# A change to a kernel

A Trainium2 kernel in Tile. Each change is traced through the code before it is run; then its result is given, and at the end why.

## The inputs

From the reference program:

~~~python
kernel_name = 'mk_seq_preln_d2_jaxref_r4_53f6dd'
~~~

The reference program's inputs, by name, type and shape:

~~~text
L0_attn_x: float32 [4, 1024, 256]
L0_attn_ln_w: float32 [256]
L0_attn_ln_b: float32 [256]
L0_attn_Wi: float32 [64, 256]
L0_attn_bi: float32 [64]
L0_attn_Wf: float32 [64, 256]
L0_attn_bf: float32 [64]
L0_attn_Wz: float32 [64, 256]
L0_attn_bz: float32 [64]
L0_attn_Wo: float32 [64, 256]
L0_attn_bo: float32 [64]
L0_attn_Wp: float32 [256, 64]
L0_attn_bp: float32 [256]
L0_ffn_w12: float32 [8, 1024, 256]
L0_ffn_w3: float32 [8, 256, 512]
L0_ffn_gate_w: float32 [8, 256]
L1_attn_Q: float32 [64, 256, 16]
L1_attn_K: float32 [64, 256, 16]
L1_attn_V: float32 [64, 256, 16]
L1_attn_W: float32 [256, 64, 16]
L1_ffn_gate_w: bfloat16 [32, 256]
L1_ffn_bias: float32 [32]
L1_ffn_W1: bfloat16 [32, 256, 128]
L1_ffn_W3: bfloat16 [32, 256, 128]
L1_ffn_W2: bfloat16 [32, 128, 256]
L1_ffn_sw1: bfloat16 [128, 256]
L1_ffn_sw3: bfloat16 [128, 256]
L1_ffn_sw2: bfloat16 [256, 128]
~~~

## The kernel

This version passes the check below. Parts that the changes do not touch are left out, as marked.

~~~python
from contextlib import ExitStack
import concourse.bass as bass
import concourse.tile as tile
from concourse import mybir
from concourse._compat import with_exitstack
from concourse.masks import make_identity
F32 = mybir.dt.float32
BF16 = mybir.dt.bfloat16
I32 = mybir.dt.int32
AF = mybir.ActivationFunctionType
ALU = mybir.AluOpType
AX = mybir.AxisListType
# ... lines 13 to 15 left out
B, S, D = 4, 1024, 256
NC_ = D // P
NT = S // P
# ... lines 19 to 23 left out
NQ_A = -(-(B * S - E0 * (P - 1)) // P)
NQ_1 = (B * S + E0 * (P - 1)) // P
NQT = (B * S * K0 + E0 * (P - 1)) // P
NH, DH = 16, 64
E1, I1, K1 = 32, 128, 4
CAP = 2 * (2 * 512) * K1 // E1
# ... lines 30 to 60 left out
):
# ... lines 62 to 71 left out
    for pr in range(B // 2):
        for hf in range(2):
            for b in (2 * pr, 2 * pr + 1):
                half = slice(hf * NT // 2, (hf + 1) * NT // 2)
                nc.sync.dma_start(out=x[b][:, half, :D], in_=x_view[b][:, half, :])
# ... lines 77 to 88 left out
    def rstd(pool, var, name):
        r = pool.tile([P, NT], F32, name=f"r_{name}", tag="ln_r")
        nc.scalar.activation(r, var, AF.Sqrt, bias=eps_t)
        nc.vector.reciprocal(r, r)
        return r
    def ln_stats(pool, b, name):
        mv = pool.tile([P, NT, 2], F32, name=f"mv_{name}", tag="ln_mv")
        for i in range(NT):
            st = pool.tile([P, 6], F32, name=f"st_{name}_{i}", tag="ln_st")
            nc.vector.bn_stats(st, x[b][:, i, :D])
            nc.vector.bn_aggr(mv[:, i, :], st)
        return mv, rstd(pool, mv[:, :, 1], name)
    def normalized_T(pool, ps_pool, ps_tag, b, mv, r, name, evacuate, keep=None, bufs=None):
        for g in range(NT // 4):
# ... lines 103 to 106 left out
            for q in range(4):
                i = 4 * g + q
                xn = pool.tile([P, D], F32, name=f"xn_{name}_{i}", tag="ln_xn", bufs=bufs)
                nc.vector.tensor_scalar(
                    xn, x[b][:, i, :D], mv[:, i, 0:1], r[:, i : i + 1], ALU.subtract, ALU.mult
                )
                if keep is not None:
# ... lines 114 to 121 left out
    def l3_prepare(b, sm, ps, tag, bufs):
        nm = f"l3_{b}"
        mv, r = ln_stats(sm, b, nm)
        xT = xtp.tile([P, NC_, S], F32, name=f"l3_xT{b}", tag="xT")
        normalized_T(
            sm, ps, tag, b, mv, r, nm,
            lambda c, t0, pt: nc.vector.tensor_copy(xT[:, c, t0 : t0 + 512], pt), bufs=bufs,
# ... lines 129 to 136 left out
    with ExitStack() as ph:
        wff = ph.enter_context(tc.tile_pool(name="w_ffn", bufs=1))
        rt = ph.enter_context(tc.tile_pool(name="l2_route", bufs=1))
        mid = ph.enter_context(tc.tile_pool(name="l2_mid", bufs=2))
        sm = ph.enter_context(tc.tile_pool(name="l2_small", bufs=2))
        ps_t = ph.enter_context(tc.tile_pool(name="l2_pst", bufs=2, space=PSUM))
        ps_h = ph.enter_context(tc.tile_pool(name="l2_psh", bufs=1, space=PSUM))
# ... lines 144 to 149 left out
        HS = S // 2
        units0 = [(pr, hf) for pr in range(B // 2) for hf in range(2)]
# ... lines 152 to 185 left out
        slots = rt.tile([P, TT, E0], F32, name="slots0")
# ... lines 187 to 191 left out
        def scatter(idx, src):
# ... lines 193 to 196 left out
            for before in sent[-LAG + 1 :]:
                tc.declare_no_dep(i, before, reason="different rows")
# ... lines 199 to 201 left out
        def stats(u, name):
            pr, hf = units0[u]
# ... lines 204 to 207 left out
            half = slice(hf * HT0, (hf + 1) * HT0)
            return [x[2 * pr + par][:, half, D + 1] for par in range(2)]
        def rstd0(var, out, name):
            for par in range(2):
                r = sm.tile([P, HT0], F32, name=f"r_{name}_{par}", tag="r", bufs=4)
                nc.scalar.activation(r, var[par], AF.Sqrt, bias=eps_t)
                nc.vector.reciprocal(out[par], r)
        def transposed(u, name, evacuate):
            tiles = tiles_of(u)
            for par in range(2):
                xns = []
                for b, i in tiles[par * HT0 : (par + 1) * HT0]:
                    xn = sm.tile([P, D + 2], F32, name=f"xn_{name}_{b}_{i}", tag="xn", bufs=4)[:, :D]
                    nc.vector.tensor_scalar(
                        xn, x[b][:, i, :D], x[b][:, i, D : D + 1], x[b][:, i, D + 1 : D + 2],
                        ALU.subtract, ALU.mult,
                    )
                    xns.append(xn)
                for c in range(NC_):
                    pt = ps_t.tile([P, HS], F32, name=f"pt_{name}_{par}_{c}", tag="t")
                    for q in range(HT0):
                        nc.tensor.transpose(
                            pt[:, q * P : (q + 1) * P], xns[q][:, c * P : (c + 1) * P], ident
                        )
                    evacuate(c, par, pt)
        carry = {}
        def tiles_of(u):
            pr, hf = units0[u]
            return [(2 * pr + par, hf * HT0 + q) for par in range(2) for q in range(HT0)]
        def l1_unit(u):
            pr, hf = units0[u]
# ... lines 239 to 250 left out
            transposed(
                u, nm,
                lambda c, par, pt: nc.scalar.activation(
                    xT[:, par, c, :], pt, AF.Identity,
                    bias=lnwb_t[:, c, 1:2], scale=lnwb_t[:, c, 0:1],
                ),
            )
            for par in range(2):
                xs = x[2 * pr + par][:, hf * HT0 : (hf + 1) * HT0, :D]
                nc.vector.tensor_tensor(
                    xs, xs, bp_t.unsqueeze(1).to_broadcast([P, HT0, D]), ALU.add
# ... lines 262 to 265 left out
            for g in (1, 0, 2, 3):
# ... lines 267 to 274 left out
                if g < 2:
                    nc.vector.tensor_scalar(gates[g], pg, bias, -20.0, ALU.add, ALU.max)
                    nc.vector.tensor_scalar_min(gates[g], gates[g], 20.0)
                else:
                    nc.scalar.activation(
                        gates[g], pg, AF.Tanh if g == 2 else AF.Sigmoid, bias=bias
# ... lines 281 to 285 left out
            if hf == 0:
# ... lines 287 to 291 left out
            nc.vector.tensor_tensor_scan(m[:, 1:], lf, li, m0, ALU.add, ALU.max)
            nc.vector.tensor_add(lf, lf, m[:, :HS])
            nc.vector.tensor_sub(lf, lf, m[:, 1:])
            nc.scalar.activation(lf, lf, AF.Exp)
            nc.vector.tensor_sub(li, li, m[:, 1:])
            nc.scalar.activation(li, li, AF.Exp)
            nc.vector.tensor_mul(z, z, li)
            nc.vector.tensor_tensor_scan(cst, lf, z, c0, ALU.mult, ALU.add)
# ... lines 300 to 302 left out
            nc.scalar.activation(cst, cst, AF.Tanh)
            nc.vector.tensor_mul(o, o, cst)
            for q in range(0, HT0, 2):
# ... lines 306 to 315 left out
                for par in range(2):
                    i = hf * HT0 + q
                    xs = x[2 * pr + par][:, i : i + 2, :D]
                    nc.vector.tensor_add(xs, xs, pos_[par])
        def l2_route(u):
# ... lines 321 to 325 left out
            transposed(u, nm, lambda c, par, pt: nc.scalar.copy(xT[:, par, c, :], pt))
# ... lines 327 to 373 left out
            nc.scalar.activation(pr, pr, AF.Exp)
            nc.vector.tensor_mul(pr, pr, msk)
            den = sm.tile([P, NU], F32, name=f"den_{u}", tag="den")
            nc.vector.tensor_reduce(den, pr, AX.X, ALU.add)
            nc.vector.reciprocal(den, den)
            nc.vector.tensor_mul(pr, pr, den.unsqueeze(2).to_broadcast([P, NU, E0]))
            for k in range(K0):
# ... lines 381 to 385 left out
                nc.vector.tensor_reduce(prob[:, k, ts], pk, AX.X, ALU.add)
# ... lines 387 to 390 left out
        def l2_count(pn, op, name):
            n = 2 * NU + 1 if op == ALU.is_le else 4 * NU
            first = 1 if op == ALU.is_le else 0
            more = sm.tile([P, D + 2], F32, name=f"more_{name}", tag="xn", bufs=4)
            more = more[:, : E0 * (n - first)].rearrange("p (e n) -> p e n", e=E0)
            nc.vector.tensor_tensor(
                more, whole[:, first:n].unsqueeze(1).to_broadcast([P, E0, n - first]),
# ... lines 398 to 400 left out
            nc.vector.tensor_reduce(cnt, more, AX.X, ALU.add)
            return cnt
        def l2_cum(cnt, name):
            n = cnt.shape[-1]
            cum = rt.tile([P, n], F32, name=f"cum_{name}")
            nc.vector.tensor_tensor_scan(cum, ones[:, :n], cnt, 0.0, ALU.mult, ALU.add)
            return cum
        def l2_shift(cum, cnt, start, base, name):
            sh = rt.tile([P, E0], F32, name=f"shift_{name}")
            nc.vector.tensor_sub(sh, cum, cnt)
            if start is not None:
                nc.vector.tensor_sub(sh, sh, start)
            nc.vector.tensor_scalar(sh, sh, float(P), float(P * base), ALU.mult, ALU.add)
            return sh
        def l2_tiles(cum, shifts, base, skip, n, name):
# ... lines 416 to 431 left out
            for w in range(2):
# ... lines 433 to 437 left out
                nc.vector.tensor_reduce(f, prod, AX.X, ALU.add)
# ... lines 439 to 441 left out
                else:
                    off = rt.tile([P, n], F32, name=f"off_{name}")
                    nc.vector.tensor_scalar(
                        off, past[:, :, ns * E0 - 1], -1.0, float(-P), ALU.add, ALU.mult
                    )
                    pos = rt.tile([P, n], F32, name=f"tile_pos_{name}")
                    nc.vector.tensor_scalar(pos, tile_no[:, skip : skip + n], float(base), None, ALU.add)
                    nc.vector.tensor_mul(off, off, pos)
                    nc.vector.tensor_add(f, f, off)
                    nc.vector.tensor_scalar(
                        i, f, val[:, 1, 0:1], -1.0, ALU.add, ALU.add
# ... lines 453 to 455 left out
        def l2_back(ts, n, shifts, bounds, name):
# ... lines 457 to 462 left out
            for j, bound in enumerate(bounds):
                lim = rt.tile([P, E0], F32, name=f"lim_{name}_{j}")
                nc.vector.scalar_tensor_tensor(lim, bound, float(P), base1, ALU.mult, ALU.add)
# ... lines 466 to 472 left out
            for k in range(K0):
# ... lines 474 to 479 left out
                nc.vector.tensor_reduce(back[:, k, :], g, AX.X, ALU.add)
# ... lines 481 to 483 left out
        def l2_load(t, src, n):
# ... lines 485 to 490 left out
            for later in sent[n:]:
                tc.declare_no_dep(i, later, reason="rows of the second pair")
            for before in sent[n - LAG : n]:
                wait_for(i, before.name, "rows of the queue")
            return xg
        def l2_rows_T(t, xg, bank):
            nc.vector.tensor_scalar(
                xg[:, :D], xg[:, :D], xg[:, D : D + 1], xg[:, D + 1 :], ALU.subtract, ALU.mult
            )
            pt = bank[:, 0].rearrange("p (c m) -> p c m", c=NC_)
            for c in range(NC_):
                nc.tensor.transpose(pt[:, c, :], xg[:, c * P : (c + 1) * P], ident)
            xgT = mid.tile([P, NC_, P], F32, name=f"xgT0_{t}", tag="xgT", bufs=3)
            nc.vector.tensor_copy(xgT, pt)
            return xgT
        pace = [None]
        def l2_hidden(t, xgT, src):
# ... lines 508 to 514 left out
            for k, pt in enumerate((ph1, ph2)):
                for c in range(NC_):
                    nc.tensor.matmul(
                        pt, xgT[:, c, :], w[:, c, k * H0 : (k + 1) * H0],
                        start=(c == 0), stop=(c == NC_ - 1),
                    )
            hid = mid.tile([P, H0], F32, name=f"hid0_{t}", tag="hid")
            pace[0] = nc.scalar.activation(hid, ph1, AF.Silu).ins
            nc.vector.tensor_mul(hid, hid, ph2)
            return hid, e
        def l2_hidden_T(t, hid):
            pt = ps_h.tile([P, H0 // P, P], F32, name=f"phT_{t}", tag="ht")
            for c in range(H0 // P):
                nc.tensor.transpose(pt[:, c, :], hid[:, c * P : (c + 1) * P], ident)
            hidT = mid.tile([P, H0 // P, P], F32, name=f"hidT_{t}", tag="hidT")
            nc.scalar.copy(hidT, pt)
# ... lines 531 to 564 left out
                        py = late[0].tile([P, D], F32, name=f"py_{t}", tag="py")
# ... lines 566 to 569 left out
        def l2_take(u, n, back_i, col, rows, behind_inst, pool, tag):
# ... lines 571 to 583 left out
            def add():
                for k in range(K0):
                    nc.vector.scalar_tensor_tensor(
                        x[b][:, i, :D], ygs[k], prob[:, k, u * NU + n : u * NU + n + 1],
                        x[b][:, i, :D], ALU.mult, ALU.add,
                    )
            return add
# ... lines 591 to 597 left out
        pn1 = l2_lengths(1, "half")
        fullA = l2_count(pn1, ALU.is_le, "whole")
        cnt1 = l2_count(pn1, ALU.is_lt, "half")
# ... lines 601 to 603 left out
        done = rt.tile([P, E0], F32, name="done")
        nc.vector.tensor_sub(done, fullA, cumA)
        nc.vector.tensor_scalar(done, done, float(NQ_A), 0.0, ALU.add, ALU.max)
        nc.vector.tensor_tensor(done, done, fullA, ALU.min)
        seg = rt.tile([P, 2 * E0], F32, name="seg")
        nc.vector.tensor_sub(seg[:, :E0], cnt1, done)
        cumB1 = l2_cum(seg[:, :E0], "B1")
        shB1 = l2_shift(cumB1, seg[:, :E0], done, NQ_A, "B1")
        back1 = l2_back(slice(0, 2 * NU), 2 * NU, [shA, shB1], [done], "1")
# ... lines 613 to 629 left out
        half = (NQT - NQ_A) // 2
        listed.append(l2_tiles(cumB, [shB1, shB2], NQ_A, 0, half, "B"))
        listed.append(l2_tiles(cumB, [shB1, shB2], NQ_A, half, NQT - NQ_A - half, "C"))
        back2 = l2_back(slice(2 * NU, 4 * NU), 2 * NU, [shA, shB1, shB2], [done, cnt1], "2")
# ... lines 634 to 644 left out
        tiles = [
            (exp_i[0:1, j : j + 1], src_i[0:1, j : j + 1], n)
            for (exp_i, src_i), n in zip(listed, (nsent1, len(sent), len(sent)))
            for j in range(exp_i.shape[-1])
        ]
        with tc.manual_schedule(engines={mybir.EngineType.PE}):
            l2_experts(tiles, behind)
        later = [
            (lambda inst, pool, u=u, n=n: l2_take(u, n, back2, (u - 2) * NU, NQT, inst, pool, "ln_xn"))
            for u, n in in_sequence(2)
        ]
    l4 = ctx.enter_context(tc.tile_pool(name="l4", bufs=1, side="right"))
    l4s = ctx.enter_context(tc.tile_pool(name="l4_small", bufs=1, side="right"))
# ... lines 658 to 675 left out
    slot1 = l4_iota("slot1", E1, CAP, 1, 0)
    slot_no = l4_iota("slot_no", NSLOT // P, P, 1, 1)
    choice = l4_iota("choice", K1, 1, -FAR, 0)
    tok4 = l4_iota("tok4", TT, K1 * P, 0, K1)
    for b in range(B):
        nc.vector.tensor_copy(x[b][:, :, XP - 1], tok4[:, b * NT : (b + 1) * NT])
    zeros1 = l4s.tile([P, 512], F32, name="zeros1", tag="shid", bufs=2)[:, :XP]
    nc.gpsimd.memset(zeros1, 0.0)
    xs_rows = xs_d.rearrange("(g p j) w -> g p j w", p=P, j=8)
    for g in range(NSLOT // (8 * P)):
        nc.sync.dma_start(out=xs_rows[g], in_=zeros1.unsqueeze(1).to_broadcast([P, 8, XP]))
    yt_rows = yt_d.rearrange("(t p k) d -> t p k d", p=P, k=K1)
    for t in range(TT):
        nc.sync.dma_start(out=yt_rows[t], in_=zeros1[:, :D].unsqueeze(1).to_broadcast([P, K1, D]))
    gates1 = l4.tile([P, TT, K1], F32, name="gates1")
    class Scatters:
        LAG = 8
        def __init__(self, out, bound):
            self.out, self.bound, self.sent = out, bound, []
        def __call__(self, idx, src):
            i = nc.gpsimd.indirect_dma_start(
                out=self.out, out_offset=bass.IndirectOffsetOnAxis(ap=idx, axis=0),
                in_=src, in_offset=None, bounds_check=self.bound, oob_is_err=False,
            ).ins
            for before in self.sent[-self.LAG + 1 :]:
                tc.declare_no_dep(i, before, reason="different rows")
            if len(self.sent) >= self.LAG:
                wait_for(i, self.sent[-self.LAG].name, "lag")
            self.sent.append(i)
        def wait(self, i):
            for before in self.sent[-self.LAG :]:
                wait_for(i, before.name, "rows")
    to_slots = Scatters(xs_d, NSLOT - 1)
    to_tokens = Scatters(yt_d, B * S * K1 - 1)
    runs1 = []
    hid1 = {}
    def rstd_pieces(var, name):
        n = var.shape[-1]
        v = l4s.tile([P, NT], F32, name=f"v_{name}", tag="rs_v")[:, :n]
        nc.vector.tensor_scalar(v, var, EPS, None, ALU.add)
        e = l4s.tile([P, NT], I32, name=f"e_{name}", tag="rs_e")[:, :n]
        nc.vector.tensor_scalar(e, v.bitcast(I32), 1, None, ALU.logical_shift_right)
        y = l4s.tile([P, NT], I32, name=f"y_{name}", tag="rs_y")[:, :n]
        nc.vector.tensor_scalar(y, e, -1.0, float(0x5F3759DF), ALU.mult, ALU.add)
# ... lines 720 to 725 stand in the diff
            nc.vector.tensor_mul(var if k == 3 else y, y, t)
    def mm2(out, lhsT, rhs, start, stop):
        for par in range(2):
            r = slice(par * DH, (par + 1) * DH)
            nc.tensor.matmul(out[r], lhsT[:, r], rhs, start=start, stop=stop)
    def l4_route(b, h, sm, ps, tag):
        nm = f"l4_{b}_{h}"
        HT = NT // 2
        half = slice(h * HT, (h + 1) * HT)
        for i in range(h * HT, (h + 1) * HT):
# ... lines 736 to 744 stand in the diff
            nc.vector.tensor_scalar(
                xn, x[b][:, i, :D], x[b][:, i, D : D + 1], x[b][:, i, D + 1 : D + 2],
# ... lines 747 to 752 stand in the diff
            pt = ps.tile([P, 512], F32, name=f"pt_{nm}_{c}", tag=tag)
            for q in range(HT):
                nc.tensor.transpose(
                    pt[:, q * P : (q + 1) * P], xns[q][:, c * P : (c + 1) * P], ident
                )
            yield "post"
            nc.scalar.copy(xT[:, c, :], pt)
        yield "pe"
        pl = ps.tile([P, HT, E1], F32, name=f"pl_{nm}", tag=tag)
        for q in range(HT):
            for c in range(NC_):
                mm2(
                    pl[:, q, :], xT[:, c, q * P : (q + 1) * P], gate1_t[:, c, :],
                    c == 0, c == NC_ - 1,
                )
# ... lines 768 to 775 stand in the diff
            selx[:, :, :E1], score, bias1_t.unsqueeze(1).to_broadcast([P, HT, E1])
        )
        top = l4s.tile([P, HT, 8], F32, name=f"top_{nm}", tag="top1")
        for q in range(HT):
            nc.vector.max(top[:, q, :], selx[:, q, :E1])
        nc.vector.memset(top[:, :, K1:], LOWEST)
        yield "dve"
        rep = l4s.tile([P, HT, E1 + 8], F32, name=f"rep_{nm}", tag="rep1")
        for q in range(HT):
# ... lines 785 to 790 stand in the diff
        else:
            nc.vector.memset(run[:, 0, :], 0.0)
        runs1.append(run)
        for q in range(HT):
            nc.vector.tensor_add(run[:, q + 1, :], run[:, q, :], mask[:, q, :])
        yield "pe"
        pp = ps.tile([P, HT, E1], F32, name=f"pos_{nm}", tag=tag)
        for par in range(2):
            r = slice(par * DH, (par + 1) * DH)
            nc.tensor.matmul(pp[r], lower[:, r], mask, start=True, stop=False)
            nc.tensor.matmul(pp[r], ones[:, r], run[:, :HT, :], start=False, stop=True)
        yield "post"
        slot = l4s.tile([P, HT, E1], F32, name=f"slot_{nm}", tag="slot1")
# ... lines 804 to 814 stand in the diff
        nc.vector.tensor_add(none, none, srt)
        row = l4s.tile([P, HT, K1], I32, name=f"row_{nm}", tag="row1")
        nc.vector.tensor_scalar(row, none, 1.0, None, ALU.subtract)
        for q in range(HT):
            for k in range(K1):
                to_slots(row[:, q, k : k + 1], x[b][:, h * HT + q, :XP])
        hid = l4s.tile([P, 512], F32, name=f"sh_{nm}", tag="shid", bufs=2)
        for w in (sw1_t, sw3_t):
            yield "pe"
            pt = ps.tile([P, 512], F32, name=f"s{0 if w is sw1_t else 1}_{nm}", tag=tag)
            for c in range(NC_):
# ... lines 826 to 835 stand in the diff
        nc.vector.tensor_mul(score, score, mask)
        nc.vector.tensor_reduce(gsum, score, AX.X, ALU.add)
        nc.vector.tensor_scalar_max(gsum, gsum, 1e-12)
# ... lines 839 to 844 stand in the diff
            )
            nc.vector.tensor_mul(eq, eq, score)
            nc.vector.tensor_reduce(
                gates1[:, b * NT + h * HT : b * NT + (h + 1) * HT, k], eq, AX.X, ALU.add
            )
    def l4_shared(b, h, ps, tag):
        hid = hid1.pop((b, h))
        for th in range(2):
            yield "pe"
            py = ps.tile([P, 2, D], F32, name=f"sy_{b}_{h}_{th}", tag=tag)
            for tq in range(2):
                t = 2 * th + tq
                mm2(py[:, tq, :], hid[:, t * P : (t + 1) * P], sw2_t, True, True)
            yield "post"
            i = h * (NT // 2) + 2 * th
            nc.vector.tensor_add(x[b][:, i : i + 2, :D], py, x[b][:, i : i + 2, :D])
    def l3_prepare_pieces(b, sm, ps, tag):
        nm = f"l3_{b}"
        mv = sm.tile([P, NT, 2], F32, name=f"mv_{nm}", tag="ln_mv", bufs=1)
        for i in range(NT):
# ... lines 865 to 873 stand in the diff
            for i in range(4 * g, 4 * g + 4):
                xn = sm.tile([P, D], F32, name=f"xn_{nm}_{i}", tag="ln_xn", bufs=4)
                nc.vector.tensor_scalar(
# ... lines 877 to 882 stand in the diff
                for q in range(4):
                    nc.tensor.transpose(
                        pt[:, q * P : (q + 1) * P], xns[q][:, c * P : (c + 1) * P], ident
                    )
                yield "post"
                nc.vector.tensor_copy(xT[:, c, g * 512 : (g + 1) * 512], pt)
        xTs[b] = xT
    def drain(pieces):
        for _ in pieces:
            pass
    with ExitStack() as ph:
        wat = ph.enter_context(tc.tile_pool(name="w_att", bufs=1))
        sm = ph.enter_context(tc.tile_pool(name="l3_small", bufs=3))
        mid = ph.enter_context(tc.tile_pool(name="l3_mid", bufs=2))
        ps_s = ph.enter_context(tc.tile_pool(name="l3_pss", bufs=4, space=PSUM))
        ps_t = ph.enter_context(tc.tile_pool(name="l3_pst", bufs=2, space=PSUM))
        ps_a = ph.enter_context(tc.tile_pool(name="l3_psa", bufs=1, space=PSUM))
        ps_p = ph.enter_context(tc.tile_pool(name="l3_psp", bufs=1, space=PSUM))
        NP = NH // 2
        HT = NT // 2
        ident_b = wat.tile([P, P], BF16, name="ident_b")
        nc.vector.tensor_copy(ident_b, ident)
        mask = wat.tile([P, HT * P], F32, name="mask_a")
        nc.gpsimd.memset(mask, 0.0)
        nc.gpsimd.affine_select(
            out=mask[:, 3 * P :], in_=mask[:, 3 * P :], compare_op=ALU.is_ge, fill=-MASKED, base=0,
            pattern=[[-1, P]], channel_multiplier=1,
        )
        NW = NT * 6
        sel_i = sm.tile([NW, NT, 2, 3], I32, name="sel_i", tag="sel_i", bufs=1)
        nc.gpsimd.iota(sel_i, pattern=[[6, NT], [1, 2], [2, 3]], base=0, channel_multiplier=-1)
        sel_z = sm.tile([NW, NT, 2, 3], F32, name="sel_z", tag="sel_z", bufs=1)
        nc.vector.tensor_scalar(sel_z, sel_i, 0.0, None, ALU.is_equal)
        sel_r = sm.tile([NW, NT, 2], F32, name="sel_r", tag="sel_r", bufs=1)
        nc.vector.tensor_reduce(sel_r, sel_z, AX.X, ALU.add)
        sel = wat.tile([NW, NT, 2, DH], BF16, name="sel")
        nc.vector.tensor_copy(sel, sel_r.unsqueeze(3).to_broadcast([NW, NT, 2, DH]))
        wq_t = wat.tile([P, NC_, NH * DH], F32, name="wq_t")
        wk_t = wat.tile([P, NC_, NH * DH], F32, name="wk_t")
        wv_t = wat.tile([P, NC_, NH * DH], F32, name="wv_t")
        for cols in (slice(0, P), slice(P, NH * DH)):
            for w, src in ((wq_t, w_q), (wk_t, w_k), (wv_t, w_v)):
                nc.sync.dma_start(out=w[:, :, cols], in_=src[:, :, cols])
# ... lines 926 to 928 left out
        GROUPS = [(0, 1), (2, 3), (4,), (5,), (6,), (7,)]
        NG = len(GROUPS)
        units = [(b, p, g) for b in range(B) for p in range(NP) for g in range(NG)]
        NU3 = len(units)
        def parts(u):
            tiles = GROUPS[units[u][2]]
# ... lines 935 to 937 left out
        def queries(b, p, hf, keys):
            nm, w, to, scale = ("k", wk_t, ks, 1.0) if keys else ("q", wq_t, qs, -1.0 / 256.0)
            cols = slice(hf * 512, hf * 512 + 512)
            held = {}
            def pe():
                held[0] = pp = ps_p.tile([P, 512], F32, name=f"p{nm}_{b}_{p}_{hf}", tag="p")
                for c in range(NC_):
                    mm2(
                        pp, w[:, c, p * P : (p + 1) * P], xTs[b][:, c, cols], c == 0, c == NC_ - 1
                    )
            def post():
                if hf == 0:
                    to[b, p] = mid.tile([P, S], F32, name=f"{nm}_{b}_{p}", tag=nm)
                nc.scalar.mul(to[b, p][:, cols], held[0], scale)
            return pe, post
        def values(b, p, hf):
            held = {}
            def pe():
                held[0] = pv = ps_p.tile([P, HT, P], F32, name=f"pv_{b}_{p}_{hf}", tag="p")
                for q in range(HT):
                    i = hf * HT + q
                    for c in range(NC_):
                        mm2(
                            pv[:, q, :], xTs[b][:, c, i * P : (i + 1) * P],
                            wv_t[:, c, p * P : (p + 1) * P], c == 0, c == NC_ - 1,
                        )
            def post():
                if hf == 0:
                    vs[b, p] = mid.tile([P, NT, P], F32, name=f"v_{b}_{p}", tag="v")
                nc.vector.tensor_copy(vs[b, p][:, hf * HT : (hf + 1) * HT, :], held[0])
            return pe, post
        wbs, wTs = {}, {}
        def norm_parts(b, p):
# ... lines 971 to 974 left out
            nc.vector.reciprocal(w, l[:, :, 0, :])
# ... lines 976 to 980 left out
        def norm_T(b, p):
            held = {}
            def pe():
                held[0] = pw = ps_p.tile([NW, P], BF16, name=f"pw_{b}_{p}", tag="p")
                nc.tensor.transpose(pw, wbs[0].rearrange("p i a b -> p (i a b)"), ident_b)
            def post():
                wTs[0] = wT = sm.tile([NW, P], BF16, name=f"wT_{b}_{p}", tag="wT", bufs=1)
                nc.vector.tensor_copy(wT, held[0])
            return pe, post
        def norm(b, p, hf):
            held = {}
            def pe():
                held[0] = pb = ps_p.tile([P, HT, P], F32, name=f"pb_{b}_{p}_{hf}", tag="p")
                for q in range(HT):
                    nc.tensor.matmul(
                        pb[:, q, :], sel[:, hf * HT + q].rearrange("k a m -> k (a m)"), wTs[0],
                        start=True, stop=True,
                    )
            def post():
                y = ys[b, p][:, hf * 512 : (hf + 1) * 512]
                nc.vector.tensor_mul(y, y, held[0].rearrange("p q m -> p (q m)"))
            return pe, post
        def l3_out(b, ps, tag):
            y = [ys.pop((b, p)) for p in range(NP)]
            for i in range(NT):
                yield "pe"
# ... lines 1007 to 1009 left out
                yield "post"
                nc.vector.scalar_tensor_tensor(
                    x[b][:, i, :D], po, 0.0625, x[b][:, i, :D], ALU.mult, ALU.add
                )
        sps, ms, pes, pts, pTs, pas = {}, {}, {}, {}, {}, {}
        def scores(u, k):
            b, p, g = units[u]
            i, kc = parts(u)[k]
            n = width(i, kc)
            for par in range(2):
                rows = slice(par * DH, (par + 1) * DH)
                t = ps_s.tile([P, 512], F32, name=f"ps_{b}_{p}_{i}_{kc}_{par}", tag="s")
                nc.tensor.matmul(
                    t[:, :n], qs[b, p][rows, i * P : (i + 1) * P],
                    ks[b, p][rows, kc * 512 : kc * 512 + n], start=True, stop=True,
                )
                sps[u, k, par] = t
        def minimum(u, k, par):
            b, p, g = units[u]
            i, kc = parts(u)[k]
            n = width(i, kc)
            t = sps[u, k, par]
            if (u, i, par) not in ms:
                ms[u, i, par] = sm.tile([P, 2], F32, name=f"nm_{b}_{p}_{i}_{par}", tag="nm", bufs=8)
            m = ms[u, i, par]
            if kc < i // HT:
                nc.vector.tensor_reduce(m[:, 0:1], t, AX.X, ALU.min)
            else:
                nc.vector.tensor_tensor_reduce(
                    out=t[:, :n], in0=t[:, :n], in1=mask[:, 512 - n :], scale=1.0,
                    scalar=-LOWEST if kc == 0 else m[:, 0:1], op0=ALU.add, op1=ALU.min,
                    accum_out=m[:, 1:2],
                )
        def exps(u, k, par):
            b, p, g = units[u]
            i, kc = parts(u)[k]
            n = width(i, kc)
            pes[u, k, par] = pe = sm.tile(
                [P, 512], F32, name=f"pe_{b}_{p}_{i}_{kc}_{par}", tag="pe", bufs=8
            )
            inst = nc.scalar.activation(
                pe[:, :n], sps.pop((u, k, par))[:, :n], AF.Exp, bias=ms[u, i, par][:, 1:2],
                scale=-1.0, accum_out=ls[b, p][:, i, kc, par : par + 1],
            )
            if kc == i // HT:
                ms.pop((u, i, par))
            return inst.ins
        def transposes(u, k):
            b, p, g = units[u]
# ... lines 1059 to 1073 left out
        def transposed_out(u, k):
            b, p, g = units[u]
            tiles = GROUPS[g]
# ... lines 1077 to 1089 left out
        def weighted(u, blocks):
            b, p, g = units[u]
            tiles = GROUPS[g]
            i0, nb = tiles[0], tiles[-1] + 1
            hf = i0 // HT
            if blocks[0] == 0 and i0 % HT == 0:
                pas[0] = ps_a.tile([P, 512], F32, name=f"pa_{b}_{p}_{hf}", tag="a")
            for j in blocks:
                a = max(j - i0, 0)
                cols = slice((i0 + a) % HT * P, (tiles[-1] % HT + 1) * P)
                for par in range(2):
                    rows = slice(par * DH, (par + 1) * DH)
                    nc.tensor.matmul(
                        pas[0][rows, cols], vs[b, p][:, j, rows], pTs[u][:, j, par, a * P :],
                        start=(j == 0), stop=(j == nb - 1),
                    )
        def weighted_out(u):
            b, p, g = units[u]
            tiles = GROUPS[g]
            hf = tiles[0] // HT
            pTs.pop(u)
            if tiles[-1] % HT == HT - 1:
                if hf == 0:
                    ys[b, p] = mid.tile([P, S], F32, name=f"y_{b}_{p}", tag="y", bufs=NP + 2)
                nc.scalar.copy(ys[b, p][:, hf * 512 : (hf + 1) * 512], pas[0])
        class Beside:
            def __init__(self):
                self.jobs, self.job, self.next = [], None, None
            def step(self):
                if self.job is None:
                    if not self.jobs:
                        return
                    self.job = self.jobs.pop(0)
                try:
                    self.next = next(self.job)
                except StopIteration:
                    self.job = self.next = None
            def piece(self):
                if self.next != "pe":
                    return None
                return self.step, self.step
            def tick(self):
                if self.next in (None, "dve"):
                    self.step()
        beside = Beside()
        for what in range(2):
            for hf in range(2):
                for f in queries(0, 0, hf, what == 1):
                    f()
        for hf in range(2):
            for f in values(0, 0, hf):
                f()
# ... lines 1142 to 1148 stand in the diff
                pair, g = divmod(s, NG)
                b, p = divmod(pair, NP)
                here, before = (b, p), divmod(pair - 1, NP)
                ahead = divmod(pair + 1, NP)
                if g == 2 and p == 0 and 0 < b < B:
                    beside.jobs.append(l3_out(b - 1, ps_p, "p"))
                if (g, p) == ((2, 0) if b else (0, 4)) and b + 1 < B:
                    beside.jobs.append(l3_prepare_pieces(b + 1, sm, ps_p, "p"))
                if g == 2 and p == 0 and 0 < b < B:
                    beside.jobs += [l4_route(b - 1, h, sm, ps_p, "p") for h in range(2)]
                    beside.jobs += [l4_shared(b - 1, h, ps_p, "p") for h in range(2)]
# ... lines 1160 to 1176 stand in the diff
                def matmuls(k):
                    piece = side[k]
                    if piece == "beside":
                        piece = beside.piece()
                    if piece is not None:
                        piece[0]()
                        pending.append(piece[1])
                def readers():
                    while pending:
# ... lines 1186 to 1231 stand in the diff
                    added.append(later[s - 1](inst, sm))
            while pending:
                pending.pop(0)()
        with tc.manual_schedule():
            run_steps()
        while beside.jobs or beside.job is not None:
            beside.step()
        drain(l3_out(B - 1, ps_s, "s"))
        for h in range(2):
            drain(l4_route(B - 1, h, sm, ps_t, "t"))
    taken.close()
    with ExitStack() as ph:
        wmo = ph.enter_context(tc.tile_pool(name="w_moe", bufs=3))
        mid = ph.enter_context(tc.tile_pool(name="l4_mid", bufs=2))
        ps_t = ph.enter_context(tc.tile_pool(name="l4_pst", bufs=2, space=PSUM))
        ps_h = ph.enter_context(tc.tile_pool(name="l4_psh", bufs=2, space=PSUM))
        ps_y = ph.enter_context(tc.tile_pool(name="l4_psy", bufs=2, space=PSUM))
        def l4_weights(g):
            es = slice(8 * g, 8 * g + 8)
            tiles = []
            for nm, src, shape in (
                ("w1", e_w1, [P, 8, NC_, I1]), ("w3", e_w3, [P, 8, NC_, I1]), ("w2", e_w2, [P, 8, D])
            ):
                w = wmo.tile(shape, F32, name=f"{nm}_g{g}", tag=f"{nm}_g")
                nc.gpsimd.dma_start(out=w, in_=src[:, es])
                tiles.append(w)
            return tiles
        ew = {g: l4_weights(g) for g in range(3)}
        xs_view = xs_d.rearrange("(e c p) w -> e p c w", c=CAP // P, p=P)
        def l4_load(e):
            xg = mid.tile([P, 2, XP], F32, name=f"xg_{e}", tag="xg", bufs=4)
            to_slots.wait(nc.sync.dma_start(out=xg, in_=xs_view[e]).ins)
            return xg
        def l4_rows_T(e, xg):
            for s in range(2):
                nc.vector.tensor_scalar(
                    xg[:, s, :D], xg[:, s, :D], xg[:, s, D : D + 1], xg[:, s, D + 1 : D + 2],
                    ALU.subtract, ALU.mult,
                )
            eq = mid.tile([P, 2, K1], F32, name=f"heq_{e}", tag="heq")
            nc.vector.tensor_tensor(
                eq, xg[:, :, D + 2 : D + 2 + K1],
                slot_no[:, 2 * e : 2 * e + 2].unsqueeze(2).to_broadcast([P, 2, K1]), ALU.is_equal,
            )
            nc.vector.tensor_mul(eq, eq, choice.unsqueeze(1).to_broadcast([P, 2, K1]))
            to = mid.tile([P, 2], F32, name=f"to_{e}", tag="to")
            nc.vector.tensor_reduce(to, eq, AX.X, ALU.add)
            to_i = mid.tile([P, 2], I32, name=f"to_i_{e}", tag="to_i", bufs=4)
            nc.vector.scalar_tensor_tensor(to_i, to, float(FAR), xg[:, :, XP - 1], ALU.add, ALU.add)
            pt = ps_t.tile([P, NC_, CAP], F32, name=f"ptg_{e}", tag="t")
            for c in range(NC_):
                for s in range(2):
                    nc.tensor.transpose(
                        pt[:, c, s * P : (s + 1) * P], xg[:, s, c * P : (c + 1) * P], ident
                    )
            xgT = mid.tile([P, NC_, CAP], F32, name=f"xgT_{e}", tag="xgT")
            nc.scalar.copy(xgT, pt)
            return xgT, to_i
        def l4_hidden(e, xgT):
# ... lines 1291 to 1298 left out
            hid = mid.tile([P, CAP], F32, name=f"eh_{e}", tag="ehid")
            nc.scalar.activation(hid, p1, AF.Silu)
            nc.vector.tensor_mul(hid, hid, p3)
            return hid
        def l4_out(e, hid, to_i):
            py = ps_y.tile([P, 2, D], F32, name=f"ey_{e}", tag="y")
            for s in range(2):
                nc.tensor.matmul(
                    py[:, s, :], hid[:, s * P : (s + 1) * P], ew[e // 8][2][:, e % 8, :],
# ... lines 1308 to 1331 left out
        for t in range(TT):
# ... lines 1333 to 1337 left out
            for k in range(K1):
                nc.vector.scalar_tensor_tensor(
                    x[b][:, i, :D], yg[:, k, :], gates1[:, t, k : k + 1], x[b][:, i, :D],
                    ALU.mult, ALU.add,
# ... lines 1342 to 1373 left out
def kernel(**inputs):
    import concourse.bacc as bacc
    from concourse.bass_utils import run_bass_kernel_spmd
# ... lines 1377 to 1387 left out
~~~

## The check

Each version is built for the chip and then run in the instruction-level simulator with its race detector on. The run must end, and the outputs must be finite and agree with the reference within bounds. A version can fail by a data race, a semaphore race, a deadlock, NaN or inf, wrong values, a read of memory that it has not written, or a refusal by the build. The simulator fills memory that was never written with NaN and refuses most reads of bytes that still belong to an earlier tile. Tile gives a tile its slot at its first write; tiles of one tag take their slots in the order in which the code first writes them, while other ready work may be reordered; a deadlock over slots is found when the kernel is built.

## Change 1, to the kernel above

~~~diff
--- before.py
+++ after.py
@@ -720,6 +720,8 @@
         y = y.bitcast(F32)
         t = l4s.tile([P, NT], F32, name=f"t_{name}", tag="rs_t")[:, :n]
         for k in range(4):
+            if k % 2 == 0:
+                yield "dve"
             nc.vector.tensor_mul(t, y, y)
             nc.vector.tensor_mul(t, t, v)
             nc.vector.tensor_scalar(t, t, -0.5, 1.5, ALU.mult, ALU.add)
@@ -736,9 +738,8 @@
             st = l4s.tile([P, 6], F32, name=f"st_{nm}_{i}", tag="st1")
             nc.vector.bn_stats(st, x[b][:, i, :D])
             nc.vector.bn_aggr(x[b][:, i, D : D + 2], st)
-            if i % 2:
-                yield "dve"
-        rstd_pieces(x[b][:, half, D + 1], nm)
+            yield "dve"
+        yield from rstd_pieces(x[b][:, half, D + 1], nm)
         xns = []
         for i in range(h * HT, (h + 1) * HT):
             xn = sm.tile([P, D], F32, name=f"xn_{nm}_{i}", tag="ln_xn", bufs=4)
@@ -747,6 +748,8 @@
                 ALU.subtract, ALU.mult,
             )
             xns.append(xn)
+            if i % 2:
+                yield "dve"
         xT = l4s.tile([P, NC_, 512], F32, name=f"xT_{nm}", tag="xT1")
         for c in range(NC_):
             yield "pe"
@@ -768,8 +771,10 @@
         yield "post"
         score = l4s.tile([P, HT, E1], F32, name=f"score_{nm}", tag="score")
         nc.scalar.activation(score, pl, AF.Exp, scale=-1.0)
+        yield "dve"
         nc.vector.tensor_scalar(score, score, 1.0, None, ALU.add)
         nc.vector.reciprocal(score, score)
+        yield "dve"
         selx = l4s.tile([P, HT, E1 + 8], F32, name=f"selx_{nm}", tag="selx")
         nc.vector.memset(selx[:, :, E1:], LOWEST)
         nc.vector.tensor_add(
@@ -785,6 +790,7 @@
             nc.vector.match_replace(rep[:, q, :], top[:, q, :], selx[:, q, :], LOWEST)
         mask = l4s.tile([P, HT, E1], F32, name=f"mask_{nm}", tag="mask1")
         nc.vector.tensor_scalar(mask, rep[:, :, :E1], LOWEST, None, ALU.is_equal)
+        yield "dve"
         run = l4s.tile([P, HT + 1, E1], F32, name=f"run_{nm}", tag="run1", bufs=2)
         if runs1:
             nc.vector.tensor_copy(run[:, 0, :], runs1[-1][:, HT, :])
@@ -804,11 +810,13 @@
         nc.vector.tensor_add(slot, pp, slot1.unsqueeze(1).to_broadcast([P, HT, E1]))
         free = l4s.tile([P, HT, E1], F32, name=f"free_{nm}", tag="free1")
         nc.vector.scalar_tensor_tensor(free, pp, float(CAP), mask, ALU.is_lt, ALU.mult)
+        yield "dve"
         nc.vector.tensor_mul(slot, slot, free)
         srt = l4s.tile([P, HT, 8], F32, name=f"srt_{nm}", tag="srt1")
         for q in range(HT):
             nc.vector.max(srt[:, q, :], slot[:, q, :])
         srt = srt[:, :, :K1]
+        yield "dve"
         nc.vector.tensor_copy(x[b][:, half, D + 2 : D + 2 + K1], srt)
         none = l4s.tile([P, HT, K1], F32, name=f"none_{nm}", tag="none1")
         nc.vector.tensor_scalar(none, srt, 0.0, float(NSLOT + 1), ALU.is_equal, ALU.mult)
@@ -826,10 +834,10 @@
                 mm2(pt, w[:, c, :], xT[:, c, :], c == 0, c == NC_ - 1)
             yield "post"
             if w is sw1_t:
-                nc.scalar.activation(hid, pt, AF.Exp, scale=-1.0)
-                nc.vector.tensor_scalar(hid, hid, 1.0, None, ALU.add)
-                nc.vector.reciprocal(hid, hid)
-            nc.vector.tensor_mul(hid, hid, pt)
+                nc.scalar.activation(hid, pt, AF.Tanh, scale=0.5)
+                nc.vector.scalar_tensor_tensor(hid, hid, 1.0, pt, ALU.add, ALU.mult)
+            else:
+                nc.vector.scalar_tensor_tensor(hid, pt, 0.5, hid, ALU.mult, ALU.mult)
         hid1[b, h] = hid
         yield "dve"
         gsum = l4s.tile([P, HT], F32, name=f"gsum_{nm}", tag="gsum1")
@@ -839,6 +847,7 @@
         nc.vector.reciprocal(gsum, gsum)
         nc.vector.tensor_mul(score, score, gsum.unsqueeze(2).to_broadcast([P, HT, E1]))
         for k in range(K1):
+            yield "dve"
             eq = l4s.tile([P, HT, E1], F32, name=f"eq_{nm}_{k}", tag="eq1")
             nc.vector.tensor_tensor(
                 eq, slot, srt[:, :, k : k + 1].to_broadcast([P, HT, E1]), ALU.is_equal
@@ -865,9 +874,8 @@
             st = sm.tile([P, 6], F32, name=f"st_{nm}_{i}", tag="ln_st", bufs=1)
             nc.vector.bn_stats(st, x[b][:, i, :D])
             nc.vector.bn_aggr(mv[:, i, :], st)
-            if i % 2:
-                yield "dve"
-        rstd_pieces(mv[:, :, 1], nm)
+            yield "dve"
+        yield from rstd_pieces(mv[:, :, 1], nm)
         xT = xtp.tile([P, NC_, S], F32, name=f"l3_xT{b}", tag="xT")
         for g in range(NT // 4):
             xns = []
@@ -877,6 +885,8 @@
                     xn, x[b][:, i, :D], mv[:, i, 0:1], mv[:, i, 1:2], ALU.subtract, ALU.mult
                 )
                 xns.append(xn)
+                if i % 2:
+                    yield "dve"
             for c in range(NC_):
                 yield "pe"
                 pt = ps.tile([P, 512], F32, name=f"pt_{nm}_{g}_{c}", tag=tag)
@@ -1142,7 +1152,7 @@
         def run_steps():
             added, pending = [], []
             inst = None
-            for s in range(NU3 + 2):
+            for s in range(NU3 + 3):
                 su = s if s < NU3 else None
                 tu = s - 1 if 1 <= s <= NU3 else None
                 vu = s - 2 if s >= 2 else None
@@ -1160,17 +1170,18 @@
                 side = []
                 more = ahead[0] < B
                 if g == 0:
-                    side = ["beside", "beside", norm_T(*before) if pair else None]
+                    side = ["beside", "beside"]
                 elif g == 1:
-                    side = ["beside"] * 3
-                    if pair:
-                        side[0], side[2] = (norm(*before, hf) for hf in range(2))
+                    side = [norm_T(*before), norm(*before, 0), "beside"] if pair else ["beside"] * 2
                 elif g == 2:
-                    side = [queries(*ahead, 0, False) if more else None, "beside"]
+                    side = [
+                        norm(*before, 1) if pair else None,
+                        queries(*ahead, 0, False) if more else None, "beside",
+                    ]
                 elif g == 3:
-                    side = [queries(*ahead, 1, False), queries(*ahead, 0, True)] if more else []
+                    side = [queries(*ahead, 1, False), queries(*ahead, 0, True), "beside"] if more else []
                 elif g == 4:
-                    side = [queries(*ahead, 1, True), values(*ahead, 0)] if more else []
+                    side = [queries(*ahead, 1, True), values(*ahead, 0), "beside"] if more else []
                 else:
                     side = [values(*ahead, 1) if more else None, "beside"]
                 side += [None] * (3 - len(side))
@@ -1186,46 +1197,40 @@
                         pending.pop(0)()
                 if tu is not None:
                     transposes(tu, 0)
-                readers()
-                if tu is not None:
                     transposed_out(tu, 0)
                 if su is not None:
                     if g == 0:
                         ls[here] = sm.tile([P, NT, 2, 2], F32, name=f"l_{b}_{p}", tag="l")
                     scores(su, 0)
+                    scores(su, 1)
                 if tu is not None:
                     transposes(tu, 1)
                 if su is not None:
-                    scores(su, 1)
-                    minimum(su, 0, 0)
-                    minimum(su, 1, 0)
+                    for par in range(2):
+                        minimum(su, 0, par)
+                        minimum(su, 1, par)
+                    exps(su, 0, 0)
+                    exps(su, 1, 0)
                 if tu is not None:
                     transposed_out(tu, 1)
-                if su is not None:
-                    exps(su, 0, 0)
-                    exps(su, 1, 0)
-                    minimum(su, 0, 1)
-                    minimum(su, 1, 1)
-                matmuls(0)
-                nb = GROUPS[units[vu][2]][-1] + 1 if vu is not None else 0
-                cut = nb // 2 if side[2] is not None else nb
-                if cut:
-                    weighted(vu, range(cut))
-                readers()
-                if su is not None:
-                    exps(su, 0, 1)
-                    inst = exps(su, 1, 1)
+                nb = GROUPS[units[vu][2]][-1] + 1 if vu is not None and vu < NU3 else 0
+                cuts = [-(-nb // 2), nb, nb] if side[2] is None else [-(-nb // 3), -(-2 * nb // 3), nb]
+                done = 0
+                for k in range(3):
+                    matmuls(k)
+                    if cuts[k] > done:
+                        weighted(vu, range(done, cuts[k]))
+                        done = cuts[k]
+                    readers()
+                    if k == 0 and su is not None:
+                        exps(su, 0, 1)
+                        inst = exps(su, 1, 1)
+                if nb:
+                    weighted_out(vu)
                 if g == 0 and pair:
                     norm_parts(*before)
-                matmuls(1)
-                if nb > cut:
-                    weighted(vu, range(cut, nb))
-                if side[2] is not None:
-                    readers()
-                    matmuls(2)
-                if vu is not None:
-                    weighted_out(vu)
-                beside.tick()
+                for _ in range(2):
+                    beside.tick()
                 if 3 <= s < len(later) + 3:
                     added.pop(0)()
                 if 1 <= s <= len(later):
~~~

### Trace

1. The hunks, in order.
- `rstd_pieces` gains yields and becomes a generator; tags `rs_v`, `rs_e`, `rs_y`, `rs_t`.
- `l4_route`: more "dve" yields, `yield from rstd_pieces`; tags `ln_xn`, `score`, `selx`, `mask1`, `slot1`, `srt1`, `eq1`.
- `hid`: Exp and reciprocal replaced by Tanh and two `scalar_tensor_tensor`; PSUM `pt`.
- `l3_prepare_pieces`: more yields, `yield from`.
- `run_steps`: one more step, s = NU3+2.
- `side` table: `norm_T` moves to g=1, `norm(.,1)` to g=2, "beside" is added at g=3 and g=4; PSUM tag "p".
- Step body: first `readers()` removed, scores and minima reordered, three-way `cuts`, `norm_parts` moved to the end, two ticks; tags "s", "pe", "nm", "a", "y".

2. Generator callers. A call without `yield from` would now do nothing. The two printed callers are both converted, and `rstd` and `rstd0` are separate functions. The jobs run one at a time through `self.job`, so the single-slot `rs_*` tiles are not claimed by a second job during a yield.

3. The new activation. silu(a) = a·sigmoid(a) = 0.5·a·(1+tanh(a/2)). The first trip gives hid = tanh(0.5a), then `(hid+1.0)*pt` = 2·silu(a). The second gives `(pt*0.5)*hid` = silu(a)·b, equal to the old value. Each `scalar_tensor_tensor` has one PSUM input, which respects the limit in the Trainium skill, "PSUM — Partial Sum Buffer", of one tensor input from PSUM per VectorE instruction. ScalarE writes `hid` before VectorE reads `pt` with `hid`, so the two readers of the bank are ordered by data.

4. Tag "p", one bank. `matmuls(k)` appends the post and `readers()` follows within the same k. Each "p" tile is therefore read before the next is allocated, and `pending` is empty at step end, so the removed first `readers()` has nothing left to do. `tick` steps only on `None` or "dve": it runs code up to a `yield "pe"` and allocates no PSUM tile. A job never rests at "post".

5. Tail steps. NU3 = 4·8·6 = 192, so s runs to 194.
- s=192: pair 32, g=0, b=4, p=0, before=(3,7), ahead=(4,1), `more` false. vu=190 (g=4, nb=7). `norm_parts(3,7)` runs at the end.
- s=193: g=1, `norm_T(3,7)`, `norm(3,7,0)`; vu=191, nb=8, cuts [3,6,8]; `weighted_out` writes the second half of `ys[3,7]`.
- s=194: g=2, `norm(3,7,1)`; vu=192 fails `vu < NU3`, nb=0, cuts [0,0,0]. su and tu are None, and the job appends need `b < B`.
No index leaves its range.

6. Order of the normalisation. `ls[before]` is completed by the exps of unit g=5, one step before `norm_parts` at g=0. `norm_T` reads `wbs[0]` at g=1, k=0, its post writes `wTs[0]`, and `norm(.,0)` reads it at k=1. The first half of `ys` is written by `weighted_out` of unit g=1 at step g=3 of its own pair. The second half is written at the end of the next pair's g=1, before `norm(.,1)` at g=2, k=0. `wTs[0]` is rewritten only six steps later.

7. Does `l3_out(b-1)` read `ys[b-1,7]` before its second half is scaled? It is appended at g=2, p=0. That step runs `norm(*before, 1)` at k=0. A "beside" at k=2 acts only `if self.next == "pe"`, and a fresh job is started only by the tick at step end. The scaling precedes every read, and `ys.pop` follows the post's lookup.

8. The cuts. g=0 of vu: tiles (0,1), nb=2, at step g=2 with side[2]="beside": cuts [1,2,2]. nb=4 gives [2,3,4]. nb=8 with pair 0 does not occur, since vu=5 falls at pair 1. Blocks stay ascending, and `pas[0]` is allocated once, when `blocks[0] == 0` and `i0 % HT == 0`. The `start` sequence in bank "a" is unchanged, and interleaved side matmuls use another bank.

9. Tag "s", 4 slots: both `scores` calls take four tiles, released by four exps in the same step, none of which depends on later TensorE work. `exps(su,0,0)` takes `m[:, 1:2]` after both minima of its par. "pe" uses 4 of 8 slots per step, read by the next step's transposes.

10. Pacing, deadline one: `xTs[b+1]` is read by `queries(*ahead, 0, False)` at p=7, g=2. "Beside" slots per pair for pair>0: g0 2, g1 1, g2 1, g3 1, g4 1, g5 1; 12 ticks. `l3_out` yields "pe","post" eight times, with no tick needed between pieces. Started at (p0,g2): pieces at g3, g4, g5, p1 g0 ×2, g1, g2, g3. The last post's step ends the job at p1 g3.
`l3_prepare_pieces` has 8+2+2 = 12 "dve" yields before the first "pe", reached on tick 13. Ticks begin at p1 g3, two per step, so tick 13 falls at p2 g3. The pieces run at g4 and g5. The second post runs on to a "dve" yield, and two ticks at g5 reach "pe". The last pieces run at p3 g0 and set `xTs`, well before p7.
For b=0, the start is (p4,g0), tick 13 at p5 g0, pieces at g1 and g2, ticks at g2, pieces at g3 and g4. It is done at p5 g4, ahead of p7 g2.

11. Deadline two: tag "y", 10 slots. The eight tiles of b-1 plus `ys[b,0]` (p0 g3) and `ys[b,1]` (end of p1 g3) make 10. The eleventh comes at p2 g3, after `l3_out` ended at p1 g3, so slots are free.

12. Deadline three: the queue must empty in order. Each `l4_route` needs about 9 ticks to the first "pe", six pieces, and about 13 further ticks: roughly 15 steps. From p3 g0, two routes take about 30 steps and end near p0 g0 of the next batch. The two `l4_shared` jobs add four pieces, about five steps, delaying the next `l3_out` to roughly p0 g5. Its eight pieces then run at p1 g0 ×2, g1 to g5 and p2 g0, ending before p2 g3 with a margin of about three steps. Preparation then ends near p4, before p7 g2. The routes spill past the tail for b=3, where `while beside.jobs` drains them before `l4_route(B-1)`, keeping `runs1` in order. `hid` has 2 slots, and both `l4_shared` jobs precede the next routes.

13. Tag `ln_xn` in `sm`: `later` takes tiles of this tag in the early steps while the new yields leave first two, then all four `xn` held across a tick. For b=0, preparation starts at s=24 and its `xn` come at s=29; the lines fixing `len(later)` and its tile counts are left out. With 16 tiles in the second pair, they would finish at s=18.

14. Weighing. The arithmetic is equivalent, the tail indices are guarded, and PSUM tag "p" is drained within each k. The riskiest new access is `l3_out` reading `ys[b-1,7]` in the step of its last scaling, closed by `if self.next != "pe": return None`. The tightest remaining margin is the "y" slot count in step 12, which holds by estimate. The forecast is a pass.

Verdict before the run: it passes the check (chance of passing: 82 in 100).

### Result

The version passed the check. It also gave the right result on a Trainium2 chip.

## Why change 1 passed

A near version deadlocked:

~~~text
DeadlockException: Deadlock detected!
Tile y_2_2_14953 (needed by I-14954, InstTensorCopy from kernel.py::1124) is waiting for a slot of tag 'y' of pool 'l3_mid' (bufs=10); all of that tag's slots are held by y_1_0_9332, y_1_1_9914, y_1_2_10479, y_1_3_11029, y_1_4_11560, y_1_5_12194, y_1_6_12724, y_1_7_13269, y_2_0_13881, y_2_1_14407.
Tile pt_2_2_5_1_1_14985 (needed by I-14987, InstMatmult from kernel.py::1078) is waiting for a slot of tag 't' of pool 'l3_pst' (bufs=2); all of that tag's slots are held by pt_2_2_5_0_0_14955, pt_2_2_5_1_0_14984.
If the tiles on a line above must be live at the same time, raise bufs= for their tag or give some of them another tag.
[cut]
~~~

From that version to this one:

~~~diff
--- before.py
+++ after.py
@@ -1180,7 +1180,7 @@
                     ]
                 elif g == 3:
-                    side = [queries(*ahead, 1, False), queries(*ahead, 0, True)] if more else []
+                    side = [queries(*ahead, 1, False), queries(*ahead, 0, True), "beside"] if more else []
                 elif g == 4:
-                    side = [queries(*ahead, 1, True), values(*ahead, 0)] if more else []
+                    side = [queries(*ahead, 1, True), values(*ahead, 0), "beside"] if more else []
                 else:
                     side = [values(*ahead, 1) if more else None, "beside"]
~~~

The weak place is tag "y", `bufs=NP + 2`, 10 slots. The eight tiles of batch b-1 stay live until the last of the eight pieces of `l3_out`. `ys[b,0]` and `ys[b,1]` fill the other two, and `weighted_out` asks for an eleventh at p2 g3. The rule, from the code and the message: `l3_out(b-1)` must end before that write. Jobs run one at a time, and a "pe" piece advances only in a "beside" slot.

With `"beside"` added at `g == 3` and `g == 4`, a pair has 7 slots. By hand count (not run), the queue empties at p7 g4 and `l3_out` ends at p1 g3, six steps early.

The near version has 5 slots. `l3_out(0)` still ends at p2 g0, but the routes and shared jobs behind it run on to p2 g0 of batch 2. `l3_out(1)` then has two of eight pieces done at p2 g3. The message matches: `y_2_2` waits while `y_1_0` to `y_1_7`, `y_2_0` and `y_2_1` hold every slot.

Under `tc.manual_schedule()` the remaining `l3_out` matmuls likely sit behind the transpose into `pt_2_2_5_1_1`, whose "t" slots wait on readers queued behind the blocked copy. That deadlock was found at build, so no program resulted.

The trace in hindsight. Steps 10 and 11 decided it: seven slots a pair, `l3_out` ending at p1 g3.

Step 12 is miscounted:
- "about 13 further ticks" is 4+2+5 = 11.
- "roughly 15 steps" is 12 a route, so "about 30 steps" is 24.
- "end near p0 g0 of the next batch" is p7 g0; the shared jobs end at p7 g4, four steps later, not "about five steps".
- "delaying the next `l3_out`" does not occur, so "about three steps" of margin is six.
- "ends near p4" is p3 g0.
- "spill past the tail for b=3" is false: the queue empties at p6 g2.

Step 14 inherits that margin. Step 13 rested on left-out lines and a guessed `len(later)`; the pass settles that `ln_xn` gives no deadlock.

To carry over. When yields are added to generator jobs paced by a fixed number of slots per step, count ticks and pieces exactly over at least two batches, because a backlog carries over. Check that the job releasing a tag's tiles ends before the write that would exceed its `bufs`.
